# A change to a kernel

A Trainium2 kernel in raw Bass. Each change is traced through the code before it is run; then its result is given, and at the end why.

## The kernel

This version passes the check below. Parts that the changes do not touch are left out, as marked.

~~~python
import math
from contextlib import ExitStack
import numpy as np
import concourse.bass as bass
from concourse import mybir
F32 = mybir.dt.float32
# ... lines 7 to 12 stand in the diff
P = 128
NB = 4
S = 256
D = 256
DC = 128
NT = NB * S // P
TOK = NB * S
KD = D // P
HALF = TOK // 2
EPS = 1e-5
MASKED = -1e30
def nc_constants():
    r = np.arange(P)
    ident = np.eye(P, dtype=np.float32)
    later = np.where(r[None, :] > r[:, None], np.float32(MASKED), np.float32(0))
    pick = np.zeros((P, 16), np.float32)
    for n in range(16):
        for part in range(3):
# ... lines 31 to 64 left out
def pack_inputs(inp):
# ... lines 66 to 72 left out
        for name, rows, shape in LAYOUT[stage]:
# ... lines 74 to 84 left out
    def spread(w):
        return w.reshape(2, 4, 4, 8, -1).transpose(0, 2, 1, 3, 4).reshape(w.shape)
# ... lines 87 to 133 left out
class Sig:
    def __init__(self, nc, ctx, name, step):
        self.h = ctx.enter_context(nc.semaphore("s_" + name))
        self.step, self.base, self.sent = step, 0, 0
    def tick(self):
        self.sent += self.step
        return self.h, self.step
    def __call__(self, n):
        return self.h, self.base + n * self.step
    def now(self):
        return self.h, self.sent
class Kern:
    def __init__(self, nc, ctx, dram, out):
        self.nc, self.ctx, self.dram, self.out = nc, ctx, dram, out
        self.pe, self.act, self.dve, self.pool, self.sp = nc.tensor, nc.scalar, nc.vector, nc.gpsimd, nc.sync
        self.sigs = {}
        self.ps = ctx.enter_context(nc.psum_tensor("ps", [P, 8, 512], F32))
        sb = self.buffers(ctx, "")
        self.x = sb("x_res", [P, NT, D])
        self.ctxT = sb("ctxT_sb", [P, TOK])
        self.kf = sb("kf", [P, 880])
        self.kb = sb("kb", [P, 768], BF16)
        self.ident = self.kf[:, 0:P]
        self.cos = self.kf[:, 128:144].rearrange("p (q d) -> p q d", q=2)
        self.sin = self.kf[:, 144:160].rearrange("p (q d) -> p q d", q=2)
        self.ones = self.kf[:, 160:288]
        self.rank = self.kf[:, 288:352].rearrange("p (t e) -> p t e", t=NT)
        self.identb = self.kb[:, 0:128]
        self.mask_qk = self.kb[:, 128:256]
        self.mask_kq = self.kb[:, 256:384]
        self.onesb = self.kb[:, 384:512]
# ... lines 165 to 170 stand in the diff
        return self.sigs[name]
    def barrier(self):
        self.nc.all_engine_barrier()
        for s in self.sigs.values():
            s.base = s.sent
    def buffers(self, cx, tag):
        def sb(name, shape, dt=F32):
            return cx.enter_context(self.nc.sbuf_tensor(tag + name, shape, dt))
        return sb
    def load(self, name, dst, src):
        self.sp.dma_start(dst, src).then_inc(*self.sig("ld_" + name, 16).tick())
    def loaded(self, name):
        return self.sigs["ld_" + name].now()
    def weights(self, stage, kind, dst=None, cx=None):
# ... lines 185 to 187 left out
        at, views = 0, {}
        for name, rows, shape in LAYOUT[kind]:
            n = int(np.prod(shape))
            v = t[0:rows, at:at + n]
            if len(shape) == 2:
                v = v.rearrange("p (a b) -> p a b", a=shape[0])
            views[name] = v
            at += n
        self.w[stage] = views
def start(k, cx):
    k.sel = k.buffers(cx, "")("sel", [P, 16, P], BF16)
    k.load("x", k.x[:, :, :], k.dram["x"])
    k.load("kf", k.kf[:, :], k.dram["k_f32"])
    k.weights("l0a", "l0a", cx=cx)
    k.load("ctx", k.ctxT[:, :], k.dram["ctxT"])
    k.weights("l0x", "ssm", cx=cx)
# ... lines 204 to 209 stand in the diff
    dve.memset(k.kb[:, 384:512], 1.0)
    dve.tensor_copy(k.kb[:, 512:768], k.kf[:, 624:880])
    pool.wait_ge(*k.loaded("kf"))
    pool.tensor_copy(k.sel[:, :, :], k.kf[:, 352:368].unsqueeze(2).to_broadcast([P, 16, P]))
    dve.wait_ge(*k.loaded("x"))
    k.pe.wait_ge(*k.loaded("l0a"))
class Norm:
    def __init__(self, k, cx, tag, dst, src):
        sb = k.buffers(cx, tag)
        self.k, self.dst, self.src = k, dst, src
        self.st, self.mv, self.r = sb("st", [P, NT, 6]), sb("mv", [P, NT, 2]), sb("r", [P, NT])
    def dve(self, rms, nth=1):
        k, dve, v = self.k, self.k.dve, self.k.sig("v")
        st, mv, r, dst, src = self.st, self.mv, self.r, self.dst, self.src
        ms, sq, xn = k.sig("mean_square"), k.sig("root"), k.sig("normed")
        for i in range(NT):
            dve.bn_stats(st[:, i, :], src[:, i, :]).then_inc(*v.tick())
# ... lines 227 to 239 left out
        dve.reciprocal(r[:, :], r[:, :]).then_inc(*v.tick())
        dve.wait_ge(*v.now())
        for i in range(NT):
            if rms:
                dve.tensor_scalar(dst[:, i, :], src[:, i, :], r[:, i:i + 1], None, ALU.mult).then_inc(*xn.tick())
# ... lines 245 to 247 left out
    def act(self, nth=1):
        self.k.act.wait_ge(*self.k.sig("mean_square")(nth))
        self.k.act.activation(self.r[:, :], self.r[:, :], ACT.Sqrt).then_inc(*self.k.sig("root").tick())
QUARTERS = ((0, 0), (0, 4), (1, 0), (1, 4))
class Turned:
    def __init__(self, k, dst, src, scale=None):
        self.k, self.dst, self.src, self.scale = k, dst, src, scale
    def pe(self, ready):
        k, tp = self.k, self.k.sig("turned")
        for g, (c, t0) in enumerate(QUARTERS):
            k.pe.wait_ge(*ready(t0 + 4))
            for j in range(4):
                last = k.pe.transpose(k.ps[:, g, j * P:(j + 1) * P], self.src[:, t0 + j, c * P:(c + 1) * P], k.ident)
            last.then_inc(*tp.tick())
# ... lines 262 to 295 left out
def project_pe(k, t, out, xT, w, bias=None):
    n = w.shape[1]
    for c in range(n):
        last = k.pe.matmul(out, xT[:, c, t * P:(t + 1) * P], w[:, c, :], start=c == 0, stop=bias is None and c == n - 1)
    if bias is not None:
        last = k.pe.matmul(out, k.ones[0:1, :], bias, start=False, stop=True)
# ... lines 302 to 305 left out
        turn = Turned(k, oT, o)
# ... lines 307 to 311 left out
        def pe():
            for t in range(NT):
                turn.wait_tile(k.pe, t)
                project_pe(k, t, k.ps[:, (4 + t) % 8, 0:D], oT, wo, bias)
        def dve():
            for t in range(NT):
                k.dve.wait_ge(*pj(t + 1))
                k.dve.tensor_tensor(acc[:, t, :], acc[:, t, :], k.ps[:, (4 + t) % 8, 0:D], ALU.add).then_inc(*v.tick())
# ... lines 320 to 322 left out
class Scan:
    def __init__(self, k, cx, tag, wname):
        sb = k.buffers(cx, tag)
        self.k, self.tag, self.wname = k, tag, wname
        self.dt, self.du, self.y = sb("dt", [P, 2, NB, S]), sb("du", [P, 2, NB, S]), sb("y", [P, 2, NB, S])
        self.An = sb("A", [P, 2, 16])
        self.bs = [sb("bst", [P, NB, S], BF16), sb("cst", [P, NB, S], BF16)]
# ... lines 330 to 335 left out
        conv, ex, u_ok = k.sig("conv"), k.sig("conv_exp"), k.sig("u_ready")
# ... lines 337 to 459 left out
    def steps(self, cx, banks):
        k, sb = self.k, self.k.buffers(cx, self.tag)
        self.b_bank, self.c_bank, self.one = banks[0], banks[-1], len(banks) == 1
        self.dA, self.dBu, self.h, self.hc = (sb(n, [P, 2, 2, S]) for n in ("dA", "dBu", "h", "hc"))
        self.b_ps, self.c_ps, self.decay = k.sig("scan_b"), k.sig("scan_c"), k.sig("scan_decay")
        self.drive, self.state, self.seen, self.summed = k.sig("scan_drive"), k.sig("scan_state"), k.sig("scan_seen"), k.sig("scan_sum")
        k.dve.memset(self.dA[:, :, :, 0:1], 0.0).then_inc(*k.sig("v").tick())
        k.act.wait_ge(*k.sig("v").now())
    def row(self, t, d):
        return t[:, d].rearrange("p b s -> p (b s)")
    def pe_b(self, i):
        k, n, hf = self.k, i // 2, i % 2
        if i:
            k.pe.wait_ge(*self.drive(2 * i))
            if self.one:
                k.pe.wait_ge(*self.seen(2 * i))
        k.pe.matmul(self.b_bank, self.sel_row(n), self.bs[0][:, 2 * hf:2 * hf + 2, :].rearrange("p b s -> p (b s)"),
                    start=True, stop=True).then_inc(*self.b_ps.tick())
    def pe_c(self, i):
        k, n, hf = self.k, i // 2, i % 2
# ... lines 480 to 487 left out
    def act(self, i):
        k, n, bb = self.k, i // 2, slice(2 * (i % 2), 2 * (i % 2) + 2)
        for d in range(2):
            if i:
                k.act.wait_ge(*self.state(2 * (i - 1) + d + 1))
            k.act.activation(self.dA[:, d, :, 1:S], self.dt[:, d, bb, 1:S], ACT.Exp, scale=self.An[:, d, n:n + 1]).then_inc(*self.decay.tick())
    def dve_drive(self, i):
        k, bb = self.k, slice(2 * (i % 2), 2 * (i % 2) + 2)
        k.dve.wait_ge(*self.b_ps(i + 1))
        for d in range(2):
            k.dve.tensor_tensor(self.row(self.dBu, d), self.du[:, d, bb].rearrange("p b s -> p (b s)"), self.b_bank, ALU.mult).then_inc(*self.drive.tick())
    def dve_scan(self, i):
        k = self.k
        for d in range(2):
            k.dve.wait_ge(*self.decay(2 * i + d + 1))
            k.dve.wait_ge(*self.drive(2 * i + d + 1))
            k.dve.tensor_tensor_scan(self.row(self.h, d), self.row(self.dA, d), self.row(self.dBu, d), 0.0, ALU.mult, ALU.add).then_inc(*self.state.tick())
# ... lines 505 to 523 left out
        gate, gated, back = k.sig("gate"), k.sig("gated"), k.sig("scan_back")
# ... lines 525 to 559 left out
def woven_attention(k, tag, q, kk, v, o, H, KV, hd, causal, scan=None):
    pe, act, dve, pool, sp, ps = k.pe, k.act, k.dve, k.pool, k.sp, k.ps
    K, NB2, NP, NG = 6 * hd, q.shape[1] // 2, H // 2, H // 4
    w0 = P if causal else S
    w1 = P if causal else S
    scale = 1.0 / math.sqrt(hd)
# ... lines 566 to 574 left out
    cleared, head_hi, head_mid, head_lo, spread = k.sig("cleared"), k.sig("head_hi"), k.sig("head_mid"), k.sig("head_lo"), k.sig("spread")
    v_ok, stacked, st_act, st_dve = k.sig("v_ready"), k.sig("stack_turned"), k.sig("stack_act"), k.sig("stack_dve")
    unit_ps, unit_max, max_turned, max_taken, max_split = k.sig("unit_ps"), k.sig("unit_max"), k.sig("max_turned"), k.sig("max_taken"), k.sig("max_split")
    rows = k.sig("max_rows", 16)
# ... lines 579 to 592 left out
                uses += [("turn", it, g) for g in turn_groups(s)]
# ... lines 594 to 598 left out
        sb = k.buffers(cx, tag)
# ... lines 600 to 606 left out
        def steps():
            for it in range(NB2 + 2):
                for s in range(NP):
                    yield it, s
# ... lines 611 to 896 left out
def small_attention(k, tag, hs, q, kk, vv, o):
    pe, act, dve, pool, sp, ps = k.pe, k.act, k.dve, k.pool, k.sp, k.ps
    hd, R, PAR, NJ, KJ, KS, NB2, causal = hs.hd, hs.R, hs.PAR, hs.NJ, hs.KJ, hs.KS, hs.NB2, hs.causal
    H, K, NO, SPO, NU, NB_ = hs.H, 3 * hs.hd, len(hs.octets), len(hs.parts), len(hs.units), 3 if hs.causal else 2
    NC = NO * SPO
    scale = 1.0 / math.sqrt(hd)
# ... lines 903 to 907 left out
    rows = k.sig("max_rows", 16)
# ... lines 909 to 934 left out
        kind, b, i = uses[place[u] - 2]
# ... lines 936 to 942 left out
    with ExitStack() as cx:
        sb = k.buffers(cx, tag)
# ... lines 945 to 1057 left out
            def high(b, is_q):
                src, st, n = (q, sq, H) if is_q else (kk, sk, KS)
                if b:
                    act.wait_ge(*turned(NT_ * b))
                    act.wait_ge(*dup_ok(2 * b))
                act.copy(st[:, :, :, 0:hd], heads_of(src, b, n)).then_inc(*hi_ok.tick())
# ... lines 1064 to 1104 left out
            def low(b, is_q):
                src, st, n, at = (q, sq, H, hd) if is_q else (kk, sk, KS, 2 * hd)
                dve.wait_ge(*hi_ok(2 * b + is_q + 1))
                dve.tensor_tensor(st[:, :, :, at:at + hd], heads_of(src, b, n), st[:, :, :, 0:hd].bitcast(F32), ALU.subtract).then_inc(*lo_ok.tick())
# ... lines 1109 to 1156 left out
        def at_pool():
            for b in range(NB2):
                for is_q in range(2):
                    st, at = (sq, 2 * hd) if is_q else (sk, hd)
                    pool.wait_ge(*hi_ok(2 * b + is_q + 1))
                    pool.tensor_copy(st[:, :, :, at:at + hd].bitcast(F32), st[:, :, :, 0:hd].bitcast(F32)).then_inc(*dup_ok.tick())
        def at_sp():
            for b in range(NB2):
                sp.wait_ge(*max_taken(b + 1))
                for par in range(PAR):
                    for r in range(2):
                        at = R * par + K + r
# ... lines 1169 to 1176 left out
def l0_attention(k, scan):
    w, v = k.w["l0a"], k.sig("v")
    pe, act, dve, pool = k.pe, k.act, k.dve, k.pool
    pj, taken, kv_taken, ones_ok = k.sig("projected"), k.sig("q_taken"), k.sig("kv_taken"), k.sig("cleared")
    with ExitStack() as cx:
        sb = k.buffers(cx, "l0a_")
# ... lines 1183 to 1185 left out
        with ExitStack() as c2:
            s2 = k.buffers(c2, "l0a_")
            xn, xT, rot = s2("xn", [P, NT, D]), s2("xT", [P, 2, TOK]), s2("rot", [P, 40, 8])
# ... lines 1189 to 1220 left out
def top2_weights(k, tag, pr, ne, cx):
    sb, dve, v = k.buffers(cx, tag), k.dve, k.sig("v")
    best, hot = [sb("m0", [P, NT]), sb("m1", [P, NT])], [sb("h0", [P, NT, 8]), sb("h1", [P, NT, 8])]
    left, key, km, tot = sb("left", [P, NT, 8]), sb("key", [P, NT, 8]), sb("km", [P, NT]), sb("tot", [P, NT])
    def bc(t):
        return t[:, :].unsqueeze(2).to_broadcast([P, NT, ne])
    src = pr
    for r in range(2):
# ... lines 1229 to 1239 left out
        if r == 0:
            dve.wait_ge(*v.now())
            dve.scalar_tensor_tensor(left[:, :, 0:ne], hot[0][:, :, 0:ne], -4.0, s, ALU.mult, ALU.add).then_inc(*v.tick())
            src = left
    dve.tensor_tensor(tot[:, :], best[0][:, :], best[1][:, :], ALU.add).then_inc(*v.tick())
    dve.wait_ge(*v.now())
    dve.reciprocal(tot[:, :], tot[:, :]).then_inc(*v.tick())
    dve.wait_ge(*v.now())
    for r in range(2):
        dve.tensor_tensor(best[r][:, :], best[r][:, :], tot[:, :], ALU.mult).then_inc(*v.tick())
    dve.wait_ge(*v.now())
    for r in range(2):
        dve.tensor_tensor(hot[r][:, :, 0:ne], hot[r][:, :, 0:ne], bc(best[r]), ALU.mult).then_inc(*v.tick())
    dve.wait_ge(*v.now())
    dve.tensor_tensor(pr[:, :, 0:ne], hot[0][:, :, 0:ne], hot[1][:, :, 0:ne], ALU.add).then_inc(*v.tick())
def l0_ffn(k, scan):
    w = k.w["l0f"]
    with ExitStack() as cx:
        sb = k.buffers(cx, "l0f_")
        h, xT = sb("h", [P, NT, D]), sb("xT", [P, 2, TOK])
        with ExitStack() as c2:
            xn = k.buffers(c2, "l0f_")("xn", [P, NT, D])
# ... lines 1262 to 1268 left out
            k.act.wait_ge(*k.loaded("l0f"))
            k.dve.wait_ge(*k.loaded("l0f"))
            at_dve()
            ln.act(1)
            rn.act(2)
            turn.act()
            turn.pe(lambda n: normed(8 + n))
            k.barrier()
# ... lines 1277 to 1285 stand in the diff
    scale = 1.0 / math.sqrt(hd)
    slab_in, out_in = [k.sig("slab0", 16), k.sig("slab1", 16)], [k.sig("out0", 16), k.sig("out1", 16)]
    proj, q_sb, k_sb, v_sb = k.sig("projected"), k.sig("q_taken"), k.sig("k_taken"), k.sig("v_ready")
    scored, peaked, weighed, inverse, normed = k.sig("scored"), k.sig("unit_max"), k.sig("weighed"), k.sig("inverse"), k.sig("out_normed")
    turned, t_act, t_dve = k.sig("stack_turned"), k.sig("stack_act"), k.sig("stack_dve")
    product, taken, out_ps, added, vc = k.sig("product"), k.sig("out_copied"), k.sig("out_ps"), k.sig("added"), k.sig("v")
# ... lines 1292 to 1310 left out
        kind, a, i = uses[place[u] - 2]
# ... lines 1312 to 1318 left out
    with ExitStack() as cx:
        sb = k.buffers(cx, "l0f_")
        slab, out_w = sb("slab", [P, 2, 896]), sb("out_w", [P, 2, 512])
        qT, kT, vt = sb("qT", [P, 2, 2, TOK]), sb("kT", [P, 2, TOK]), sb("v", [P, 2, NT, hd])
        oT, pr, pT = sb("oT", [P, 2, 2, TOK]), sb("probs", [P, 3, 2, 384]), sb("probsT", [P, 2, 2, 384])
        neg, tot = sb("neg", [P, 3, 2, 2]), sb("tot", [P, 3, 2, 2])
        def at_pe():
            def project(g, i):
# ... lines 1327 to 1330 left out
                if i < 6:
                    hf, m2 = i // 3, i % 3
                    at, n = (512, P) if m2 == 2 else (0, D)
# ... lines 1334 to 1404 left out
        def at_act():
# ... lines 1406 to 1431 left out
            def take_out(u):
                g, b, p = split(u)
                act.wait_ge(*product(u + 1))
                if u % 8 == 0 and g >= 2:
                    act.wait_ge(*out_ps(4 * (g - 1)))
                act.copy(oT[:, g % 2, p, b * S:(b + 1) * S], ring("V", u, 0)[:, 0:S]).then_inc(*taken.tick())
# ... lines 1438 to 1447 left out
        def at_dve():
# ... lines 1449 to 1470 left out
            def add(g, i):
# ... lines 1472 to 1475 left out
                dve.tensor_tensor(hv, hv, ring("O", g, i), ALU.add).then_inc(*added.tick())
# ... lines 1477 to 1488 left out
        def at_pool():
# ... lines 1490 to 1496 left out
        def at_sp():
            for g in range(NG):
                if g >= 2:
                    sp.wait_ge(*proj(7 * (g - 1)))
                sp.dma_start(slab[:, g % 2, :], k.dram["g_l0f"][g, :, 0:896]).then_inc(*slab_in[g % 2].tick())
                if g >= 2:
                    sp.wait_ge(*out_ps(4 * (g - 1)))
                sp.dma_start(out_w[:, g % 2, :], k.dram["g_l0f"][g, :, 896:1408]).then_inc(*out_in[g % 2].tick())
            for s in (slab_in[0](4), slab_in[1](4), out_in[0](4), out_in[1](4)):
                sp.wait_ge(*s)
        at_pe()
        at_act()
        at_dve()
# ... lines 1510 to 1522 stand in the diff
        def at_pe():
            turn.pe(k.sig("normed"))
# ... lines 1525 to 1530 stand in the diff
            act.wait_ge(*taken(1))
            act.activation(pr[:, :, :], pr[:, :, :], ACT.Exp).then_inc(*ex.tick())
        def at_dve():
# ... lines 1534 to 1537 left out
            dve.tensor_reduce(mx[:, :], ps, AX.X, ALU.max).then_inc(*v.tick())
            dve.wait_ge(*v.now())
            dve.tensor_tensor(pr[:, :, :], ps, bc(mx), ALU.subtract).then_inc(*taken.tick())
            dve.wait_ge(*ex(1))
            dve.tensor_reduce(sm[:, :], pr[:, :, :], AX.X, ALU.add).then_inc(*v.tick())
            dve.wait_ge(*v.now())
# ... lines 1544 to 1699 stand in the diff
    pe, act, dve, pool, ps = k.pe, k.act, k.dve, k.pool, k.ps
    pj, taken, padded, conv = k.sig("projected"), k.sig("q_taken"), k.sig("cleared"), k.sig("conv")
    turned, kv_sb, f_ps, f_sb, kern_ps, kern_sb = k.sig("turned"), k.sig("kv_taken"), k.sig("freq_ps"), k.sig("freq_sb"), k.sig("kern_ps"), k.sig("kern_sb")
    pre, prod_d, prod_p, y_ps, y_ok = k.sig("pool_chain"), k.sig("prod_dve"), k.sig("prod_pool"), k.sig("y_ps"), k.sig("y_ready")
    with ExitStack() as cx:
        sb = k.buffers(cx, "l1a_")
        dft, q, kv = sb("dft", [P, 4, 2, 256]), sb("q", [P, 2, NB, S]), sb("kv", [P, 2, NB, S])
        k.load("dft", dft[:, :, :, :].rearrange("p a b c -> p (a b c)"), k.dram["k_dft"])
        for e in (pe, act, dve):
            e.wait_ge(*k.loaded("l1a"))
        with ExitStack() as c2:
            s2 = k.buffers(c2, "l1a_")
            xn, xT = s2("xn", [P, NT, D]), s2("xT", [P, 2, TOK])
# ... lines 1713 to 1715 left out
            def at_pe():
                turn.pe(k.sig("normed"))
                turn.wait_tile(pe, 7)
                for i, (n, dst, off, d, hf) in enumerate(JOBS):
                    if i >= 8:
                        pe.wait_ge(*taken(i - 7))
# ... lines 1722 to 1724 left out
            def at_act():
                norm.act()
                turn.act()
                for i, (n, dst, off, d, hf) in enumerate(JOBS):
                    act.wait_ge(*pj(i + 1))
                    act.activation(dst[:, d, 2 * hf:2 * hf + 2, off:off + S], ps[:, (4 + i) % 8, :].rearrange("p (b s) -> p b s", s=S),
                                   ACT.Identity, bias=w["b" + n][:, d:d + 1]).then_inc(*taken.tick())
# ... lines 1732 to 1753 left out
        with ExitStack() as c2:
# ... lines 1755 to 1760 left out
            def flat(t):
                return t.rearrange("p b d -> p (b d)")
# ... lines 1763 to 1837 left out
    def __init__(self, k, M, I):
        self.k, self.M, self.I = k, M, I
    def act(self, src, slot, n):
        k = self.k
        if n >= 3:
            k.act.wait_ge(*k.sig("quant_done")(n - 2))
        k.act.activation(self.I[:, slot, :], src, ACT.Square).then_inc(*k.sig("quant_sq").tick())
# ... lines 1845 to 1852 left out
        k, M, I, v = self.k, self.M[:, slot, :], self.I[:, slot, :], self.k.sig("v")
# ... lines 1854 to 1862 left out
        k, M, I = self.k, self.M[:, slot, :], self.I[:, slot, :]
# ... lines 1864 to 1867 left out
        k, M, I = self.k, self.M[:, slot, :], self.I[:, slot, :]
# ... lines 1869 to 1872 left out
        k, M, I = self.k, self.M[:, slot, :], self.I[:, slot, :]
# ... lines 1874 to 1891 left out
    def at_pool():
        for i in range(C + 1):
            if i < C and not mine(i):
                quant.pool_mid(i % 3, i)
            if i:
                quant.pool_out(col(w8, i - 1), (i - 1) % 3, i - 1)
# ... lines 1898 to 1901 left out
    pe, act, dve, pool, ps = k.pe, k.act, k.dve, k.pool, k.ps
# ... lines 1903 to 1905 left out
    af_ok, done, down, o_sb, added = k.sig("act_f32"), k.sig("quant_done"), k.sig("down"), k.sig("out_copied"), k.sig("added")
    with ExitStack() as cx:
        sb = k.buffers(cx, "l1f_")
        raw = sb("raw", [P, 6144])
        k.weights("l1f", "l1f", raw)
        w8, x8 = sb("w8", [P, 6144], BF16), sb("x8", [P, 2, TOK], F8)
        M, I, act8 = sb("M", [P, 3, HALF]), sb("I", [P, 3, HALF]), sb("act8", [P, 2, 8, HALF], BF16)
# ... lines 1913 to 1972 left out
            def take_out(t):
                act.wait_ge(*down(t + 1))
                if t >= 2:
                    act.wait_ge(*added(t - 1))
                act.copy(ob[:, t % 2, :], ps[:, 6 + t % 2, 0:D]).then_inc(*o_sb.tick())
# ... lines 1978 to 2013 left out
        def at_pool():
            for n in range(N + 1):
                if n:
                    if not mine(n - 1):
                        quant.pool_mid((n - 1) % 3, n - 1)
                    quant.pool_out(act8[:, (n - 1) // 8, (n - 1) % 8, :], (n - 1) % 3, n - 1)
# ... lines 2020 to 2031 left out
    pe, act, dve, pool, ps = k.pe, k.act, k.dve, k.pool, k.ps
# ... lines 2033 to 2035 left out
        sb = k.buffers(cx, "l2a_")
# ... lines 2037 to 2090 left out
            def at_pool():
                pool.memset(vv[:, :, :, :], 1.0).then_inc(*ones_ok.tick())
# ... lines 2093 to 2106 left out
    pe, act, dve, pool, sp, ps = k.pe, k.act, k.dve, k.pool, k.sp, k.ps
    hd, H, N = 128, 16, NB * 16
    scale = 1.0 / math.sqrt(hd)
# ... lines 2110 to 2114 left out
    p_ps, p_sb, product, o_sb, out_ps, added = k.sig("turned"), k.sig("probs_taken"), k.sig("product"), k.sig("out_copied"), k.sig("out_ps"), k.sig("added")
# ... lines 2116 to 2129 left out
        kind, b, i = uses[place[u] - 2]
# ... lines 2131 to 2136 left out
        return kt_sb(8 * b + i + 1) if kind == "turn" else vo_sb(i + 1)
    with ExitStack() as cx:
        sb = k.buffers(cx, "l2x_")
        xT, wk, wq, wvo = sb("xT", [P, 2, TOK]), sb("wk", [P, 2048]), sb("wq", [P, 2, 2048]), sb("wvo", [P, H, D])
# ... lines 2141 to 2156 left out
        rs, gg, mx, neg = sb("rs", [P, 2, 2, 2, H]), sb("gg", [P, 1]), sb("mx", [P, 3, 2]), sb("neg", [P, 3, 2])
        tot, rc = sb("tot", [P, 3, 2]), sb("rc", [P, 3, 2])
        pr, pT, oT = sb("probs", [P, 3, 2, S]), sb("pT", [P, 2, 2, S]), sb("oT", [P, 2, S])
# ... lines 2160 to 2340 left out
                dve.tensor_scalar(KT[b % 2][:, 2 * i:2 * i + 2, :].rearrange("p h s -> p (h s)"), bank("turn", b, i), gg[:, 0:1], None, ALU.mult).then_inc(*kt_sb.tick())
# ... lines 2342 to 2401 left out
    pe, act, dve, pool, sp, ps, v = k.pe, k.act, k.dve, k.pool, k.sp, k.ps, k.sig("v")
# ... lines 2403 to 2406 left out
        sb = k.buffers(cx, "l2f_")
        h, xT = sb("h", [P, NT, D]), sb("xT", [P, 2, TOK])
# ... lines 2409 to 2477 left out
        pr, cw = sb("pr", [P, NT, 8]), sb("cw", [P, NT, 8])
# ... lines 2479 to 2482 left out
    pe, act, dve, ps = k.pe, k.act, k.dve, k.ps
    pj, ex = k.sig("projected"), k.sig("router_exp")
    with ExitStack() as cx:
        xn = k.buffers(cx, "l2f_")("xn2", [P, NT, D])
        norm, turn = Norm(k, cx, "l2f_rn2", xn, h), Turned(k, xT, xn, w["ln2"])
# ... lines 2488 to 2514 left out
    pe, act, dve, pool, sp, ps, v = k.pe, k.act, k.dve, k.pool, k.sp, k.ps, k.sig("v")
    NE = 8
    ew_in = [k.sig("slab0", 16), k.sig("slab1", 16)]
    up1, up3, ex, gated, hidden, down, added = k.sig("up1"), k.sig("up3"), k.sig("relu"), k.sig("gated"), k.sig("g_hi"), k.sig("down"), k.sig("added")
    with ExitStack() as cx:
        sb = k.buffers(cx, "l2f_")
# ... lines 2521 to 2596 left out
    pe, act, dve, pool, ps = k.pe, k.act, k.dve, k.pool, k.ps
    pj, q_sb, ones_ok = k.sig("projected"), k.sig("q_taken"), k.sig("cleared")
    with ExitStack() as cx:
        sb = k.buffers(cx, "l3a_")
# ... lines 2601 to 2634 left out
    pe, act, dve, ps = k.pe, k.act, k.dve, k.ps
    pj, qk_sb, e_ps, neg, ex, prob = k.sig("projected"), k.sig("q_taken"), k.sig("scored"), k.sig("unit_max"), k.sig("weighed"), k.sig("prob_sums")
    p_ps, p_act, p_dve, o_ps = k.sig("stack_turned"), k.sig("stack_act"), k.sig("stack_dve"), k.sig("out_ps")
    with ExitStack() as cx:
        sb = k.buffers(cx, "l3x_")
        xn, xT, qk = sb("xn", [P, NT, D]), sb("xT", [P, 2, TOK]), sb("qk", [P, 2, TOK])
        at, aT, mx, sm = sb("at", [P, NT, D]), sb("aT", [P, 2, TOK]), sb("mx", [P, NT]), sb("sm", [P, NT])
        norm, turn = Norm(k, cx, "l3x_", xn, k.x), Turned(k, xT, xn)
# ... lines 2643 to 2705 left out
    pe, act, dve, pool, ps, v = k.pe, k.act, k.dve, k.pool, k.ps, k.sig("v")
# ... lines 2707 to 2745 left out
            def downward(t):
                pe.wait_ge(*hidden(F * (t // 4 + 1)))
                if t >= 2:
                    pe.wait_ge(*added(t - 1))
                for f in range(F):
                    last = pe.matmul(ps[:, 6 + t % 2, 0:D], hT[:, f, t * P:(t + 1) * P], wd[:, f, :], start=f == 0, stop=f == F - 1)
                last.then_inc(*down.tick())
# ... lines 2753 to 2795 left out
def store(k):
    done = k.sig("stored", 16)
    k.sp.dma_start(k.out, k.x[:, :, :]).then_inc(*done.tick())
    k.sp.wait_ge(*done.now())
# ... lines 2800 to 2838 left out
~~~

## The check

Each version is built for the chip and then run in the instruction-level simulator with its race detector on. The run must end, and the outputs must be finite and agree with the reference within bounds. A version can fail by a data race, a semaphore race, a deadlock, NaN or inf, wrong values, a read of memory that it has not written, or a refusal by the build. The simulator fills memory that was never written with NaN and refuses most reads of bytes that still belong to an earlier tile.

## Change 1, to the kernel above

~~~diff
--- before.py
+++ after.py
@@ -7,6 +7,7 @@
 F32R = mybir.dt.float32r
 BF16 = mybir.dt.bfloat16
 U32 = mybir.dt.uint32
+I32 = mybir.dt.int32
 ALU = mybir.AluOpType
 ACT = mybir.ActivationFunctionType
 AX = mybir.AxisListType
@@ -165,6 +166,7 @@
         self.ident_swap = self.kb[:, 512:640]
         self.mask_swap = self.kb[:, 640:768]
         self.w = {}
+        self.scratch = {n: nc.dram_tensor("scratch_" + n, (NBLK * BLOCK, D), F32, kind="Internal").ap() for n in ("rows", "results")}
     def sig(self, name, step=1):
         if name not in self.sigs:
             self.sigs[name] = Sig(self.nc, self.ctx, name, step)
@@ -204,6 +206,10 @@
     k.weights("l1x", "ssm", cx=cx)
     k.weights("l0f", "l0f", cx=cx)
     dve, pool = k.dve, k.pool
+    zero, zeroed = k.buffers(cx, "")("zero", [P, D]), k.sig("zeroed")
+    pool.memset(zero[:, :], 0.0).then_inc(*zeroed.tick())
+    k.sp.wait_ge(*zeroed.now())
+    k.load("clear", k.scratch["rows"].rearrange("(q p) d -> p q d", p=P), zero[:, :].unsqueeze(1).to_broadcast([P, NBLK * BLOCK // P, D]))
     dve.wait_ge(*k.loaded("kf"))
     dve.tensor_copy(k.kb[:, 0:128], k.ident)
     dve.tensor_copy(k.kb[:, 128:384], k.kf[:, 368:624])
@@ -1277,9 +1283,9 @@
         scan.prepare()
         l0f_attention(k, h, xT)
         with ExitStack() as c2:
-            pr = k.buffers(c2, "l0f_")("pr", [P, NT, 8])
-            l0f_router(k, h, xT, pr)
-            l0f_experts(k, scan, h, xT, pr)
+            xn, slots = k.buffers(c2, "l0f_")("xn2", [P, NT, D]), Slots(k, c2)
+            l0f_router(k, h, xT, xn, slots)
+            l0f_experts(k, scan, h, xn, slots)
 def l0f_attention(k, h, xT):
     pe, act, dve, pool, sp, ps = k.pe, k.act, k.dve, k.pool, k.sp, k.ps
     hd, NG, N = 64, 8, 64
@@ -1510,13 +1516,89 @@
         at_pool()
         at_sp()
         k.barrier()
-def l0f_router(k, h, xT, pr):
+BLOCK, NBLK = 256, 15
+class Slots:
+    def __init__(self, k, cx):
+        sb = k.buffers(cx, "l0f_")
+        self.k = k
+        self.hot, self.weight = [sb("hot0", [P, NT, 8]), sb("hot1", [P, NT, 8])], [sb("w0", [P, NT]), sb("w1", [P, NT])]
+        self.slot, self.expert = sb("slot", [P, 2, NT], U32), sb("expert", [P, NBLK], I32)
+        self.before, self.again, self.limit, self.block = sb("before", [P, P]), sb("again", [P, 8, NT]), sb("limit", [P, 4]), sb("block", [P, NBLK])
+        self.s = {n: sb("s_" + n, shape) for n, shape in (("left", [P, NT, 8]), ("key", [P, NT, 8]), ("km", [P, NT]), ("tot", [P, NT]),
+                  ("cnt", [P, 8, NT]), ("inc", [P, 8, NT]), ("exc", [P, 8, NT]), ("over", [P, 8, 4]), ("blocks", [P, 8]), ("end", [P, 8]),
+                  ("base", [P, 8]), ("at", [P, 8, NT]), ("pick", [P, NT, 8]), ("sl", [P, 2, NT]), ("past", [P, NBLK, 8]), ("ex", [P, NBLK]))}
+    def pool_constants(self):
+        pool, made = self.k.pool, self.k.sig("tables")
+        pool.memset(self.again[:, :, :], 1.0).then_inc(*made.tick())
+        for i in range(4):
+            pool.memset(self.limit[:, i:i + 1], 256.0 * i)
+        for j in range(NBLK):
+            last = pool.memset(self.block[:, j:j + 1], float(j))
+        last.then_inc(*made.tick())
+        pool.wait_ge(*made(1))
+        pool.memset(self.again[:, :, 0:1], 0.0).then_inc(*made.tick())
+    def pe(self):
+        k, s = self.k, self.s
+        pe, counted, ranked = k.pe, k.sig("counted"), k.sig("ranked")
+        flat = lambda t: t[:, :, :].rearrange("p e t -> p (e t)")
+        pe.wait_ge(*counted(1))
+        pe.matmul(k.ps[:, 5, 0:64], self.before[:, :], flat(s["cnt"]), start=True, stop=False)
+        pe.matmul(k.ps[:, 5, 0:64], k.ones, flat(s["exc"]), start=False, stop=True)
+        pe.matmul(k.ps[:, 6, 0:8], k.ones, s["inc"][:, :, NT - 1], start=True, stop=True).then_inc(*ranked.tick())
+    def dve(self, pr):
+        k, s, dve, v = self.k, self.s, self.k.dve, self.k.sig("v")
+        counted, ranked, sorted_ = k.sig("counted"), k.sig("ranked"), k.sig("sorted")
+        best, hot = self.weight, self.hot
+        def bc(t):
+            return t[:, :].unsqueeze(2).to_broadcast([P, NT, 8])
+        def step(op):
+            op.then_inc(*v.tick())
+            dve.wait_ge(*v.now())
+        dve.tensor_scalar(self.before[:, :], k.kf[:, 368:496], 0.0, None, ALU.is_lt)
+        src = pr
+        for r in range(2):
+            dve.wait_ge(*v.now())
+            step(dve.tensor_reduce(best[r][:, :], src[:, :, :], AX.X, ALU.max))
+            step(dve.tensor_tensor(s["key"][:, :, :], src[:, :, :], bc(best[r]), ALU.is_equal))
+            step(dve.tensor_tensor(s["key"][:, :, :], s["key"][:, :, :], k.rank, ALU.mult))
+            step(dve.tensor_reduce(s["km"][:, :], s["key"][:, :, :], AX.X, ALU.max))
+            step(dve.tensor_tensor(hot[r][:, :, :], s["key"][:, :, :], bc(s["km"]), ALU.is_equal))
+            if r == 0:
+                step(dve.scalar_tensor_tensor(s["left"][:, :, :], hot[0][:, :, :], -4.0, src[:, :, :], ALU.mult, ALU.add))
+                src = s["left"]
+        step(dve.tensor_tensor(s["cnt"][:, :, :].rearrange("p e t -> p t e"), hot[0][:, :, :], hot[1][:, :, :], ALU.add))
+        dve.wait_ge(*k.sig("tables")(3))
+        flat = lambda t: t[:, :, :].rearrange("p e t -> p (e t)")
+        step(dve.tensor_tensor_scan(flat(s["inc"]), flat(self.again), flat(s["cnt"]), 0.0, ALU.mult, ALU.add))
+        dve.tensor_tensor(s["exc"][:, :, :], s["inc"][:, :, :], s["cnt"][:, :, :], ALU.subtract).then_inc(*counted.tick())
+        step(dve.tensor_tensor(s["tot"][:, :], best[0][:, :], best[1][:, :], ALU.add))
+        step(dve.reciprocal(s["tot"][:, :], s["tot"][:, :]))
+        for r in range(2):
+            dve.tensor_tensor(best[r][:, :], best[r][:, :], s["tot"][:, :], ALU.mult)
+        dve.wait_ge(*ranked(1))
+        step(dve.tensor_tensor(s["over"][:, :, :], k.ps[:, 6, 0:8].unsqueeze(2).to_broadcast([P, 8, 4]),
+                               self.limit[:, :].unsqueeze(1).to_broadcast([P, 8, 4]), ALU.is_gt))
+        step(dve.tensor_reduce(s["blocks"][:, :], s["over"][:, :, :], AX.X, ALU.add))
+        step(dve.tensor_tensor_scan(s["end"][:, :], k.ones[:, 0:8], s["blocks"][:, :], 0.0, ALU.mult, ALU.add))
+        step(dve.tensor_tensor(s["base"][:, :], s["end"][:, :], s["blocks"][:, :], ALU.subtract))
+        step(dve.scalar_tensor_tensor(s["at"][:, :, :], s["base"][:, :].unsqueeze(2).to_broadcast([P, 8, NT]), float(BLOCK),
+                                      k.ps[:, 5, 0:64].rearrange("p (e t) -> p e t", e=8), ALU.mult, ALU.add))
+        for r in range(2):
+            step(dve.tensor_tensor(s["pick"][:, :, :], hot[r][:, :, :], s["at"][:, :, :].rearrange("p e t -> p t e"), ALU.mult))
+            step(dve.tensor_reduce(s["sl"][:, r, :], s["pick"][:, :, :], AX.X, ALU.add))
+        dve.tensor_copy(self.slot[:, :, :], s["sl"][:, :, :]).then_inc(*sorted_.tick())
+        step(dve.tensor_tensor(s["past"][:, :, :], s["end"][:, :].unsqueeze(1).to_broadcast([P, NBLK, 8]),
+                               self.block[:, :].unsqueeze(2).to_broadcast([P, NBLK, 8]), ALU.is_le))
+        step(dve.tensor_reduce(s["ex"][:, :], s["past"][:, :, :], AX.X, ALU.add))
+        step(dve.tensor_scalar(s["ex"][:, :], s["ex"][:, :], 7.0, None, ALU.min))
+        dve.tensor_copy(self.expert[:, :], s["ex"][:, :]).then_inc(*sorted_.tick())
+def l0f_router(k, h, xT, xn, slots):
     w, v = k.w["l0f"], k.sig("v")
     pe, act, dve = k.pe, k.act, k.dve
     pj, taken, ex = k.sig("projected"), k.sig("q_taken"), k.sig("router_exp")
     with ExitStack() as cx:
         sb = k.buffers(cx, "l0f_")
-        xn, mx, sm = sb("xn2", [P, NT, D]), sb("mx", [P, NT]), sb("sm", [P, NT])
+        pr, mx, sm = sb("pr", [P, NT, 8]), sb("mx", [P, NT]), sb("sm", [P, NT])
         norm, turn = Norm(k, cx, "l0f_rn2", xn, h), Turned(k, xT, xn, w["ln2"])
         def bc(t):
             return t[:, :].unsqueeze(2).to_broadcast([P, NT, 8])
@@ -1525,6 +1607,7 @@
             turn.wait_tile(pe, 7)
             for t in range(NT):
                 project_pe(k, t, k.ps[:, 4, t * 8:(t + 1) * 8], xT, w["gw"])
+            slots.pe()
         def at_act():
             norm.act()
             turn.act()
@@ -1544,156 +1627,212 @@
             dve.reciprocal(sm[:, :], sm[:, :]).then_inc(*v.tick())
             dve.wait_ge(*v.now())
             dve.tensor_tensor(pr[:, :, :], pr[:, :, :], bc(sm), ALU.mult).then_inc(*v.tick())
-            top2_weights(k, "l0f_t2", pr, 8, cx)
+            slots.dve(pr)
         at_pe()
         at_act()
         at_dve()
+        slots.pool_constants()
         k.barrier()
-def l0f_experts(k, scan, h, xT, pr):
+def l0f_experts(k, scan, h, xn, slots):
+    w = k.w["l0f"]
     pe, act, dve, pool, sp, ps = k.pe, k.act, k.dve, k.pool, k.sp, k.ps
-    NS, W = 32, 1536
-    raw_in = [k.sig("slab0", 16), k.sig("slab1", 16)]
-    x_hi, x_lo, w_hi, w_lo = k.sig("x_hi"), k.sig("x_lo"), k.sig("w_hi"), k.sig("w_lo")
-    up1, up3, relu, gated, g_hi, g_lo = k.sig("up1"), k.sig("up3"), k.sig("relu"), k.sig("gated"), k.sig("g_hi"), k.sig("g_lo")
-    down, added = k.sig("down"), k.sig("added")
+    NS, W, AHEAD = 4 * NBLK, 1536, 4
+    raw_in = [k.sig(f"slab{i}", 16) for i in range(4)]
+    rows_in = [k.sig("out0", 16), k.sig("out1", 16)]
+    spread, stored, fetched = k.sig("rows_spread", 16), [k.sig("blk0", 16), k.sig("blk1", 16)], k.sig("rows_fetched", 16)
+    x_ps, x_hi, x_lo, w_hi, w_lo = k.sig("x_ps"), k.sig("x_hi"), k.sig("x_lo"), k.sig("w_hi"), k.sig("w_lo")
+    up1, up3, relu, gated = k.sig("up1"), k.sig("up3"), k.sig("relu"), k.sig("gated")
+    down, taken, added = k.sig("down"), k.sig("out_copied"), k.sig("added")
+    xs, ys = k.scratch["rows"], k.scratch["results"]
+    def block_rows(t, j):
+        return t[j * BLOCK:(j + 1) * BLOCK, :].rearrange("(q p) d -> p q d", p=P)
+    def scan_at(n):
+        i = n // 2 + AHEAD
+        return i if n % 2 == 0 and i < 32 else None
     with ExitStack() as cx:
         sb = k.buffers(cx, "l0f_")
-        xh, xl = sb("xh", [P, 2, TOK], F32R), sb("xl", [P, 2, TOK], F32R)
-        raw, wh, wl = sb("raw", [P, 2, W]), sb("wh", [P, 2, W], F32R), sb("wl", [P, 2, W], F32R)
-        gh, gl = sb("gh", [P, 2, 2, HALF], F32R), sb("gl", [P, 2, 2, HALF], F32R)
-        rl, gf = sb("rl", [P, 2, HALF]), sb("gf", [P, 2, HALF])
-        scan.steps(cx, [ps[:, 6, :], ps[:, 7, :]])
-        def part(t, buf, at, c):
-            return t[:, buf, at:at + 512].rearrange("p (c n) -> p c n", c=2)[:, c, :]
+        xb, yb = sb("xb", [P, 2, 2, D]), sb("yb", [P, 2, 2, D])
+        xh, xl = sb("xh", [P, 2, 2, BLOCK], F32R), sb("xl", [P, 2, 2, BLOCK], F32R)
+        raw, wh, wl = sb("raw", [P, 4, W]), sb("wh", [P, 2, 1024], F32R), sb("wl", [P, 2, 1024], F32R)
+        rl, gf = sb("rl", [P, 2, 512]), sb("gf", [P, 3, 512])
+        scan.steps(cx, [ps[:, 7, :]])
+        def part(t, n, at, c):
+            return t[:, n % 2, at:at + 512].rearrange("p (c n) -> p c n", c=2)[:, c, :]
         def at_pe():
-            def up(s, hf):
-                buf, r = s % 2, slice(hf * HALF, (hf + 1) * HALF)
-                if hf == 0:
-                    pe.wait_ge(*w_lo(s + 1))
-                for f in range(2):
-                    n = (2 * s + hf) * 2 + f
-                    for i, (at, ready, free) in enumerate(((0, up1, relu), (512, up3, gated))):
-                        bank = ps[:, (2 * n + i) % 4, :]
-                        if n >= 2:
-                            pe.wait_ge(*free(n - 1))
+            def turn(j):
+                pe.wait_ge(*rows_in[j % 2](j // 2 + 1))
+                if j:
+                    pe.wait_ge(*x_lo(2 * j))
+                for c in range(2):
+                    for q in range(2):
+                        last = pe.transpose(ps[:, 6, c * BLOCK + q * P:c * BLOCK + (q + 1) * P], xb[:, j % 2, q, c * P:(c + 1) * P], k.ident)
+                last.then_inc(*x_ps.tick())
+            def up(n):
+                j = n // 4
+                if n % 4 == 0:
+                    pe.wait_ge(*x_lo(2 * j + 2))
+                pe.wait_ge(*w_lo(n + 1))
+                for i, (at, ready, free) in enumerate(((0, up1, relu), (512, up3, gated))):
+                    bank = ps[:, (2 * n + i) % 4, :]
+                    if n >= 2:
+                        pe.wait_ge(*free(n - 1))
+                    for f in range(2):
+                        out, fs = bank[:, f * BLOCK:(f + 1) * BLOCK], slice(f * P, (f + 1) * P)
                         for c in range(2):
-                            hi, lo = part(wh, buf, at, c)[:, f * P:(f + 1) * P], part(wl, buf, at, c)[:, f * P:(f + 1) * P]
-                            pe.matmul(bank, hi, xh[:, c, r], start=c == 0, stop=False)
-                            pe.matmul(bank, hi, xl[:, c, r], start=False, stop=False)
-                            last = pe.matmul(bank, lo, xh[:, c, r], start=False, stop=c == 1)
-                        last.then_inc(*ready.tick())
-            def downward(s, hf):
-                buf = s % 2
-                pe.wait_ge(*g_lo(2 * (2 * s + hf) + 2))
-                for t in range(4):
-                    n = (2 * s + hf) * 2 + t // 2
-                    out = ps[:, 4 + n % 2, t % 2 * D:(t % 2 + 1) * D]
-                    if t % 2 == 0 and n >= 2:
-                        pe.wait_ge(*added(2 * (n - 1)))
+                            hi, lo = part(wh, n, at, c)[:, fs], part(wl, n, at, c)[:, fs]
+                            pe.matmul(out, hi, xh[:, j % 2, c, :], start=c == 0, stop=False)
+                            pe.matmul(out, hi, xl[:, j % 2, c, :], start=False, stop=False)
+                            last = pe.matmul(out, lo, xh[:, j % 2, c, :], start=False, stop=c == 1)
+                    last.then_inc(*ready.tick())
+            def downward(n):
+                j, s = n // 4, n % 4
+                pe.wait_ge(*gated(n + 1))
+                if s == 0 and j >= 2:
+                    pe.wait_ge(*taken(j - 1))
+                for q in range(2):
                     for f in range(2):
-                        hi, lo = gh[:, hf, f, t * P:(t + 1) * P], gl[:, hf, f, t * P:(t + 1) * P]
-                        pe.matmul(out, hi, part(wh, buf, 1024, f), start=f == 0, stop=False)
-                        pe.matmul(out, hi, part(wl, buf, 1024, f), start=False, stop=False)
-                        last = pe.matmul(out, lo, part(wh, buf, 1024, f), start=False, stop=f == 1)
-                    if t % 2:
-                        last.then_inc(*down.tick())
-            pe.wait_ge(*x_lo(2))
-            for s in range(NS):
-                scan.pe_b(s)
-                scan.pe_c(s)
-                up(s, 0)
-                if s:
-                    downward(s - 1, 1)
-                up(s, 1)
-                downward(s, 0)
-            downward(NS - 1, 1)
+                        last = pe.matmul(ps[:, 4 + j % 2, q * D:(q + 1) * D], gf[:, n % 3, f * BLOCK + q * P:f * BLOCK + (q + 1) * P],
+                                         raw[:, n % 4, 1024 + f * D:1024 + (f + 1) * D], start=s == 0 and q == 0 and f == 0, stop=s == 3 and q == 1 and f == 1)
+                last.then_inc(*down.tick())
+            for i in range(AHEAD):
+                scan.pe_b(i)
+                scan.pe_c(i)
+            turn(0)
+            for n in range(NS):
+                if scan_at(n):
+                    scan.pe_b(scan_at(n))
+                up(n)
+                if scan_at(n):
+                    scan.pe_c(scan_at(n))
+                if n:
+                    downward(n - 1)
+                if n % 4 == 1 and n // 4 + 1 < NBLK:
+                    turn(n // 4 + 1)
+            downward(NS - 1)
         def at_act():
-            def cut(s):
-                act.wait_ge(*raw_in[s % 2](s // 2 + 1))
-                if s >= 2:
-                    act.wait_ge(*down(4 * (s - 1)))
-                act.copy(wh[:, s % 2, :], raw[:, s % 2, :]).then_inc(*w_hi.tick())
-            def high(n):
-                act.wait_ge(*gated(n + 1))
-                if n >= 4:
-                    act.wait_ge(*down(2 * (n // 2 - 1)))
-                act.copy(gh[:, n // 2 % 2, n % 2, :], gf[:, n % 2, :]).then_inc(*g_hi.tick())
-            for c in range(2):
-                act.copy(xh[:, c, :], xT[:, c, :]).then_inc(*x_hi.tick())
+            def cut(n):
+                act.wait_ge(*raw_in[n % 4](n // 4 + 1))
+                if n >= 2:
+                    act.wait_ge(*up3(n - 1))
+                act.copy(wh[:, n % 2, :], raw[:, n % 4, 0:1024]).then_inc(*w_hi.tick())
+            def take_rows(j):
+                act.wait_ge(*x_ps(j + 1))
+                if j >= 2:
+                    act.wait_ge(*up3(4 * (j - 1)))
+                for c in range(2):
+                    act.activation(xh[:, j % 2, c, :], ps[:, 6, c * BLOCK:(c + 1) * BLOCK], ACT.Identity, scale=w["ln2"][:, c:c + 1]).then_inc(*x_hi.tick())
+            def take_out(j):
+                act.wait_ge(*down(4 * j + 4))
+                if j >= 2:
+                    act.wait_ge(*stored[j % 2](j // 2))
+                act.copy(yb[:, j % 2, :, :].rearrange("p q d -> p (q d)"), ps[:, 4 + j % 2, :]).then_inc(*taken.tick())
+            for i in range(AHEAD):
+                scan.act(i)
             cut(0)
-            for s in range(NS):
-                scan.act(s)
-                for i in range(4):
-                    n = 4 * s + i
-                    act.wait_ge(*up1(n + 1))
-                    if n >= 2:
-                        act.wait_ge(*gated(n - 1))
-                    act.activation(rl[:, n % 2, :], ps[:, (2 * n) % 4, :], ACT.Relu).then_inc(*relu.tick())
-                    if n:
-                        high(n - 1)
-                    if i == 1 and s + 1 < NS:
-                        cut(s + 1)
-            high(4 * NS - 1)
+            take_rows(0)
+            for n in range(NS):
+                if n + 1 < NS:
+                    cut(n + 1)
+                if scan_at(n):
+                    scan.act(scan_at(n))
+                act.wait_ge(*up1(n + 1))
+                if n >= 2:
+                    act.wait_ge(*gated(n - 1))
+                act.activation(rl[:, n % 2, :], ps[:, (2 * n) % 4, :], ACT.Relu).then_inc(*relu.tick())
+                if n % 4 == 1 and n // 4 + 1 < NBLK:
+                    take_rows(n // 4 + 1)
+                if n % 4 == 1 and n >= 4:
+                    take_out(n // 4 - 1)
+            take_out(NBLK - 1)
         def at_dve():
+            def low_rows(j):
+                for c in range(2):
+                    dve.wait_ge(*x_hi(2 * j + c + 1))
+                    dve.scalar_tensor_tensor(xl[:, j % 2, c, :], ps[:, 6, c * BLOCK:(c + 1) * BLOCK], w["ln2"][:, c:c + 1],
+                                             xh[:, j % 2, c, :].bitcast(F32), ALU.mult, ALU.subtract).then_inc(*x_lo.tick())
             def gate(n):
                 dve.wait_ge(*up3(n + 1))
                 dve.wait_ge(*relu(n + 1))
+                if n >= 3:
+                    dve.wait_ge(*down(n - 2))
+                dve.tensor_tensor(gf[:, n % 3, :], rl[:, n % 2, :], ps[:, (2 * n + 1) % 4, :], ALU.mult).then_inc(*gated.tick())
+            for i in range(AHEAD):
+                scan.dve_drive(i)
+                scan.dve_scan(i)
+                scan.dve_seen(i)
+            low_rows(0)
+            for n in range(NS):
+                i, was = scan_at(n), scan_at(n - 1) if n else None
+                if i:
+                    scan.dve_drive(i)
+                if was:
+                    scan.dve_seen(was)
+                gate(n)
+                if i:
+                    scan.dve_scan(i)
+                if n % 4 == 1 and n // 4 + 1 < NBLK:
+                    low_rows(n // 4 + 1)
+        def at_pool():
+            pool.wait_ge(*k.loaded("clear"))
+            for r in range(2):
+                for t in range(NT):
+                    pool.indirect_dma_start(xs, bass.IndirectOffsetOnAxis(slots.slot[:, r, t:t + 1], 0), xn[:, t, :], None).then_inc(*spread.tick())
+            for i in range(AHEAD):
+                scan.pool(i)
+            for n in range(NS):
+                pool.wait_ge(*w_hi(n + 1))
                 if n >= 2:
-                    dve.wait_ge(*g_lo(n - 1))
-                dve.tensor_tensor(gf[:, n % 2, :], rl[:, n % 2, :], ps[:, (2 * n + 1) % 4, :], ALU.mult).then_inc(*gated.tick())
-            def low(n):
-                dve.wait_ge(*g_hi(n + 1))
-                dve.tensor_tensor(gl[:, n // 2 % 2, n % 2, :], gf[:, n % 2, :], gh[:, n // 2 % 2, n % 2, :].bitcast(F32), ALU.subtract).then_inc(*g_lo.tick())
-            def accumulate(s, hf):
-                e = s // 4
-                for t in range(4):
-                    n = (2 * s + hf) * 2 + t // 2
-                    to = h[:, hf * 4 + t, :]
-                    dve.wait_ge(*down(n + 1))
-                    if s:
-                        dve.wait_ge(*added(4 * (2 * (s - 1) + hf) + t + 1))
-                    dve.scalar_tensor_tensor(to, ps[:, 4 + n % 2, t % 2 * D:(t % 2 + 1) * D], pr[:, hf * 4 + t, e:e + 1], to,
-                                             ALU.mult, ALU.add).then_inc(*added.tick())
-            for c in range(2):
-                dve.wait_ge(*x_hi(c + 1))
-                dve.tensor_tensor(xl[:, c, :], xT[:, c, :], xh[:, c, :].bitcast(F32), ALU.subtract).then_inc(*x_lo.tick())
-            for s in range(NS):
-                scan.dve_drive(s)
-                for i in range(4):
-                    n = 4 * s + i
-                    gate(n)
-                    if n:
-                        low(n - 1)
-                    if i == 0 and s:
-                        accumulate(s - 1, 0)
-                    if i == 0:
-                        scan.dve_scan(s)
-                    if i == 2 and s:
-                        accumulate(s - 1, 1)
-                    if i == 2:
-                        scan.dve_seen(s)
-            low(4 * NS - 1)
-            accumulate(NS - 1, 0)
-            accumulate(NS - 1, 1)
-            dve.wait_ge(*added(8 * NS))
-            dve.tensor_tensor(k.x[:, :, :], k.x[:, :, :], h[:, :, :], ALU.add)
-        def at_pool():
-            for s in range(NS):
-                pool.wait_ge(*w_hi(s + 1))
-                pool.tensor_tensor(wl[:, s % 2, :], raw[:, s % 2, :], wh[:, s % 2, :].bitcast(F32), ALU.subtract).then_inc(*w_lo.tick())
-                if s:
-                    scan.pool(s - 1)
-            scan.pool(NS - 1)
+                    pool.wait_ge(*up3(n - 1))
+                pool.tensor_tensor(wl[:, n % 2, :], raw[:, n % 4, 0:1024], wh[:, n % 2, :].bitcast(F32), ALU.subtract).then_inc(*w_lo.tick())
+                if n and scan_at(n - 1):
+                    scan.pool(scan_at(n - 1))
         def at_sp():
-            for s in range(NS):
-                if s >= 2:
-                    sp.wait_ge(*w_lo(s - 1))
-                sp.dma_start(raw[:, s % 2, :], k.dram["e_l0f"][s]).then_inc(*raw_in[s % 2].tick())
+            def load_rows(j):
+                if j >= 2:
+                    sp.wait_ge(*x_ps(j - 1))
+                sp.dma_start(xb[:, j % 2, :, :], block_rows(xs, j)).then_inc(*rows_in[j % 2].tick())
+            def load_slab(n, e):
+                if n >= 4:
+                    sp.wait_ge(*down(n - 3))
+                sp.dma_start(raw[:, n % 4, :], k.dram["e_l0f"][bass.ds(e * 4 + n % 4, 1), :, :].rearrange("o p n -> p (o n)")).then_inc(*raw_in[n % 4].tick())
+            def store(j):
+                sp.wait_ge(*taken(j + 1))
+                sp.dma_start(block_rows(ys, j), yb[:, j % 2, :, :]).then_inc(*stored[j % 2].tick())
+            for n in range(NS + 3):
+                if n < NS:
+                    if n % 4 == 0:
+                        e = sp.value_load(slots.expert[0:1, n // 4:n // 4 + 1], min_val=0, max_val=7)
+                    load_slab(n, e)
+                if n == 1:
+                    sp.wait_ge(*spread(2 * NT))
+                    load_rows(0)
+                if n % 4 == 3 and n // 4 + 1 < NBLK:
+                    load_rows(n // 4 + 1)
+                if n >= 10 and (n - 10) % 4 == 0:
+                    store((n - 10) // 4)
+            store(NBLK - 1)
+            for s in stored:
+                sp.wait_ge(*s.now())
         at_pe()
         at_act()
         at_dve()
         at_pool()
         at_sp()
+        k.barrier()
+    with ExitStack() as cx:
+        yg = k.buffers(cx, "l0f_")("yg", [P, 2, NT, D])
+        for t in range(NT):
+            for r in range(2):
+                pool.indirect_dma_start(yg[:, r, t, :], None, ys, bass.IndirectOffsetOnAxis(slots.slot[:, r, t:t + 1], 0)).then_inc(*fetched.tick())
+        for t in range(NT):
+            for r in range(2):
+                if r == 0:
+                    dve.wait_ge(*fetched(2 * NT))
+                else:
+                    dve.wait_ge(*added(2 * t + 1))
+                dve.scalar_tensor_tensor(h[:, t, :], yg[:, r, t, :], slots.weight[r][:, t:t + 1], h[:, t, :], ALU.mult, ALU.add).then_inc(*added.tick())
+        dve.wait_ge(*added(2 * NT))
+        dve.tensor_tensor(k.x[:, :, :], k.x[:, :, :], h[:, :, :], ALU.add)
         k.barrier()
 def l1_attention(k):
     w, v = k.w["l1a"], k.sig("v")
~~~

### Trace

1. Hunks in order.
- Imports: `I32`.
- `Kern`: DRAM scratch `rows` and `results`, 15*256 = 3840 rows of 256.
- `start`: buffer `zero`, signal `zeroed`, DMA `clear`.
- `l0_ffn`: `xn2` and `Slots` replace the outer `pr`.
- `Slots`: sort buffers, signals `tables`, `counted`, `ranked`, `sorted`, banks 5 and 6.
- Router: `pr` becomes local, and three calls into `slots` are added.
- Experts: 60 slabs in 15 blocks. Banks 0-3 hold up, 4-5 down, 6 turned rows, 7 the scan. There are four `slab` signals and new row, scatter and store signals, then a gather into `yg`.

2. Clear. `pool.memset(zero...)` ticks `zeroed`, SP waits, then the DMA writes 30 rows per partition from a repeated source. A source may repeat. The scatter is preceded by `pool.wait_ge(*k.loaded("clear"))`. Padding rows are therefore zero rather than NaN, which closes this read.

3. Constants. `again` ticks 1, the last `block` memset ticks 2, and the second write to `again` waits for `made(1)` and ticks 3. DVE waits for `tables(3)`. The `limit` memsets carry no increment but precede the ticking one on Pool. Each Q7 core handles its own partitions in order and completion needs all eight cores, so tick 2 covers them.

4. Is `before` ready for PE? Its write has no increment. `counted` comes from a later DVE instruction, and the Trainium skill gives the VectorE queue as strict FIFO. Several `v.now()` waits on later DVE instructions lie between. PE reads after `counted(1)`.

5. Slot arithmetic. `inc` is a running count over t that restarts at t=0, and `exc` excludes its own tile. Bank 5 gets `before.T @ cnt + ones.T @ exc`: the first matmul has start=True and the second accumulates. Bank 6 gets totals from `inc[:, :, NT-1]`. With `before[p,q]=1` for q>p, this is the number of earlier tokens. The packing of `kf` columns 368:496 and of `ones` over all partitions is left out, so the verdict does not rest on it. Limits 0, 256, 512, 768 give ceil(count/256) for counts to 1024. Counts sum to 2048, so the blocks total at most floor(8+8*255/256)=15, equal to `NBLK`. The largest slot is below 3840. Unused blocks clamp to expert 7 and store results that no slot names.

6. Same-engine reads in `Slots.dve`. Every `step` increments `v` and waits. `exc` is not read by DVE. The `best` multiplications follow `step(reciprocal)`, and their results are read after the barrier. DVE reads banks 5 and 6 after `ranked(1)`, whose tick is on the last of the three matmuls; matmuls complete in order. Each instruction has only one PSUM tensor input.

7. Scatter. There are 16 indirect DMAs, 128 rows each. Could indices repeat? A token has two distinct experts, and prefix ranks are distinct inside an expert, so slots are unique. They share `rows_spread`, but the only wait is `spread(2 * NT)`, the full 256. An intermediate count is never used. SP waits before `load_rows(0)`.

8. SP against PE. Slabs 0-3 need no wait. Slab 4 waits for `down(1)`. Rows 0 are issued at n=1, so PE can reach downward(0). Rows j are issued at SP n=4j-1, where the slab waits for `down(4j-4)`. PE reaches turn(j) at n=4j-3 after downward(4j-4), so no cycle forms. At j=7 this is SP 27, `down(24)`, against PE n=25 after 25 downs. The last, j=14, is SP 55, `down(52)`, PE n=53. For j>=2 the overwrite of `xb` waits for `x_ps(j-1)`, the turn of block j-2.

9. Stores. ACT `take_out(j)` runs at n=4j+5 and SP store(j) at 10+4j. For j=0, down(4) comes from PE n=4. For j=13 the store is at n=62, inside `range(63)`, and block 14 follows the loops. `take_out(j)` waits for `stored[j%2](j//2)`: j=2 needs one store and j=14 needs seven. SP reaches store(j-2) at 4j+2, before slab 4j+6 is loaded, so this resolves as well.

10. Slab rings. `wh[n%2]` and `wl[n%2]` are overwritten after `up3(n-1)`, which is slab n-2. `raw[n%4]` is reloaded after `down(n-3)`, slab n-4. `gf[n%3]` waits for `down(n-2)`, slab n-3. `rl[n%2]` waits for `gated(n-1)`. Up banks `(2n+i)%4` wait for `relu(n-1)` and `gated(n-1)`. At n=59, banks 2 and 3 reuse slab 57.

11. PSUM groups. In up, f=0 is complete before f=1 starts in the same bank, so cleared bits lose nothing. In down, start is true only at s=0,q=0,f=0. The q=1 half finds clear bits and overwrites, and later slabs add. Bank `4+j%2` waits for `taken(j-1)`, block j-2.

12. Row ring. `xh[j%2]` waits for `up3(4*(j-1))`, all of block j-2, and `xl` follows `x_hi`. Bank 6 is retransposed only after `x_lo(2*j)`. Do ACT and DVE share bank 6? After `x_hi(2*j+1)` DVE reads columns 0:256 while ACT may read 256:512. Nothing orders this pair. The Trainium skill's PSUM page says reads against reads can collide on silicon. The bytes are disjoint and both sides only read, so no memory access conflicts in the usual race sense. Whether the simulator reports a read pair in one bank is not shown. This remains an open risk.

13. Scan. Four steps run first, then even n runs i=n//2+4, ending at n=54 with i=31; `seen` and `pool` follow at n=55. All 32 run. `pe_b` waits for `drive(2*i)` and `seen(2*i)` because there is one bank. Seen(i-1) sits on DVE n-1 before its gate, and drive(i) precedes gate(n). ACT waits for the state of i-1, scanned at n-2. The one-bank body of `pe_c` is left out, though `self.one` is a provided mode. Its pool partner runs at the matching n.

14. Dynamic slab. `e` is read from `slots.expert[0:1, ...]` after the router's barrier, within 0..7, so `e*4+n%4` is at most 31. The slice is one 1536-wide row per partition. Fifteen `value_load`s use SP registers, whose limit the Trainium skill does not give.

15. Operands and space. Matmul pairs are F32R with F32R, or F32 with F32 (`gf`, `raw`). `xl` has one PSUM input and an SBUF `xh` view. The old expert buffers hold 76 KiB. The new ones hold 66 KiB, plus 8 for `xn2`, about 6 for slots and 1 for `zero`. Growth is a few KiB and the total cannot be formed.

16. Gather. SP waits for both stores, then the barrier, then Pool gathers all 16 pieces. DVE waits for `fetched(16)` in full; r=1 waits for `added(2*t+1)`. The final add waits for `added(16)`. Dropping `xT` as expert input is matched by `scale=w["ln2"]` on the unscaled `xn`.

17. Weighing. No certain fault was found. The riskiest new access is the expert row read through scatter, closed by `sp.wait_ge(*spread(2 * NT))`. Doubts remain on the shared reads of bank 6, on how the detector sees sixteen unordered scatters to disjoint rows, and on unprinted space and registers. The forecast is a pass.

Verdict before the run: it passes the check (chance of passing: 64 in 100).

### Result

The version failed with a data race.

~~~text
PsumBankConflict: PSUM bank conflict (core 0): DVE READ(ps) and the earlier Activation READ(ps) both use PSUM bank 6, partitions 0-31, and nothing orders them: the earlier instruction is Activation instruction #700 and engine DVE is only synchronized with Activation instructions through #699.
Prior Instruction I-11319 : ACT Activation out=[dt.float32r@l0f_xh_set+256:[[1024, 128], [1, 256]]] in=[dt.float32@ps_set+3328:[[4096, 128], [1, 256]], 0, dt.float32@w_l0f_set+3:[[20, 128], [1, 1]], 0] func=ActivationFunctionType.Identity  update:S[s_x_hi]++1
Current Instruction I-11947 : DVE TensorScalarPtr wait:S[s_x_hi]>=1 out=[dt.float32r@l0f_xl_set:[[1024, 128], [1, 256]]] in=[dt.float32@ps_set+3072:[[4096, 128], [1, 256]], dt.float32@w_l0f_set+2:[[20, 128], [1, 1]], dt.float32@l0f_xh_set:[[1024, 128], [1, 256]]] op0=AluOpType.mult reverse0=False op1=AluOpType.subtract reverse1=False apply_transpose=False is_tensor_scalar_addr=False is_scalar_tensor_tensor=True is_tensor_tensor_scan=False negate_second_output=False  update:S[s_x_lo]++1
~~~

## Trying a fix

Step 12 found this. ACT instruction #700 reads ps+3328, bank 6 columns 256:512, for c=1; DVE, released by s_x_hi>=1, reads ps+3072 for c=0. A repair must make DVE wait for x_hi(2*j+2) before either read. No second such pair shows in print.

~~~diff
--- before.py
+++ after.py
@@ -1747,6 +1747,6 @@
         def at_dve():
             def low_rows(j):
+                dve.wait_ge(*x_hi(2 * j + 2))
                 for c in range(2):
-                    dve.wait_ge(*x_hi(2 * j + c + 1))
                     dve.scalar_tensor_tensor(xl[:, j % 2, c, :], ps[:, 6, c * BLOCK:(c + 1) * BLOCK], w["ln2"][:, c:c + 1],
                                              xh[:, j % 2, c, :].bitcast(F32), ALU.mult, ALU.subtract).then_inc(*x_lo.tick())
~~~

Both ACT reads of a block now finish before DVE reads bank 6. The next block's ACT reads follow x_ps, whose transposes follow x_lo(2*j) of the earlier blocks, so the reverse order holds too. The count 2*j+2 was already awaited at c=1, and ACT's two activations of a block wait for nothing that follows DVE's c=0 subtraction of that block, so no deadlock is added. The first rows were read after all sixteen scatters. Later blocks, the stores and the gather remain untested. Chance of passing: 80 in 100.

The patched version passed the check.

The run confirms that one wait for `x_hi(2 * j + 2)` ends the conflict on bank 6, and that the later blocks, the stores and the gather raise no further fault in the check; the patched version was not run on a chip. The patch cures the fault. The "must" before the patch is too strong: a wait of ACT's c=1 read for DVE's c=0 read, `x_lo(2 * j + 1)`, would order the same pair. The patch gives up the overlap of DVE's c=0 subtraction with ACT's c=1 activation, which was the fault itself.

## Why change 1 failed

The Trainium skill's PSUM page gives the deciding rule: two engines must not access one bank × quadrant at the same time, reads against reads and disjoint columns included. Before the change, `act.copy(xh[:, c, :], xT[:, c, :])` and the DVE subtraction read the input from SBUF, so the same wait per `c` met no PSUM bank. A chip would be exposed too: where such reads overlap, the page reports `PSUM_COLLISION`, status 1004 and mostly wrong data.

The trace in hindsight. Step 12 found the pair and the missing order, and left it as an open risk. Its "no memory access conflicts in the usual race sense" speaks of bytes only, while the check goes by bank and partitions and reports the conflict as a data race. Step 17 carried the pair as one doubt among several, although the order is missing whatever the schedule. It went wrong in calling the expert row read the riskiest new access and in forecasting a pass.

The recounts of steps 8 and 9 hold, as do the 76 and 66 KiB of step 15. Its "about 6 for slots" is too high: the printed shapes in `Slots` add up to about 4 KiB per partition, which leaves the growth at a few KiB. The scatter doubt of step 17 raised no failure in the patched version.

To carry over. When a change lets two of TensorE, ScalarE and VectorE access one PSUM bank × quadrant, check that each access of one engine is ordered, before or after, against each access of the other, even when both only read and their columns are disjoint.
